# A change to a kernel

A Trainium2 kernel in raw Bass. Each change is traced through the code before it is run; then its result is given, and at the end why.

## The inputs

From the reference program:

~~~python
kernel_name = 'mk_hybrid_d1_jaxref_r8_083d00'
~~~

The reference program's inputs, by name, type and shape:

~~~text
L0_attn_a_x: float32 [32, 256, 128]
L0_attn_a_rel_pos: float32 [16, 256]
L0_attn_a_in_proj_w: float32 [384, 128]
L0_attn_a_in_proj_b: float32 [384]
L0_attn_a_out_w: float32 [128, 128]
L0_attn_a_out_b: float32 [128]
L0_attn_a_w1: float32 [512, 128]
L0_attn_a_b1: float32 [512]
L0_attn_a_w2: float32 [128, 512]
L0_attn_a_b2: float32 [128]
L0_attn_a_ln1_g: float32 [128]
L0_attn_a_ln1_b: float32 [128]
L0_attn_a_ln2_g: float32 [128]
L0_attn_a_ln2_b: float32 [128]
L0_attn_b_Wz: float32 [128, 128]
L0_attn_b_bz: float32 [128]
L0_attn_b_Wh: float32 [128, 128]
L0_attn_b_bh: float32 [128]
L0_attn_b_gamma: float32 [128]
L0_attn_b_beta: float32 [128]
L0_ffn_router_w: float32 [8, 128]
L0_ffn_gate_w: float32 [8, 128, 256]
L0_ffn_gate_b: float32 [8, 256]
L0_ffn_up_w: float32 [8, 128, 256]
L0_ffn_up_b: float32 [8, 256]
L0_ffn_down_w: float32 [8, 256, 128]
L0_ffn_down_b: float32 [8, 128]
~~~

## The kernel

This version passes the check below. Parts that the changes do not touch are left out, as marked.

~~~python
import concourse.bass as bass
from concourse import mybir
from contextlib import ExitStack, contextmanager
F32 = mybir.dt.float32
F32R = mybir.dt.float32r
BF16 = mybir.dt.bfloat16
F16 = mybir.dt.float16
I32 = mybir.dt.int32
U32 = mybir.dt.uint32
ALU = mybir.AluOpType
ACT = mybir.ActivationFunctionType
AXX = mybir.AxisListType.X
P = 128
# ... lines 14 to 17 left out
        self.engine, self.semaphore, self.base, self.n = engine, semaphore, 0, 0
# ... lines 19 to 28 left out
def moments(nc, ch, stats, mom):
    ch.mark(nc.vector.tensor_tensor(mom[:, 0, :], stats[:, :, 1], stats[:, :, 4], ALU.add))
    ch.mark(nc.vector.tensor_tensor(mom[:, 1, :], stats[:, :, 1], stats[:, :, 4], ALU.subtract))
    ch.step(nc.vector.tensor_tensor(mom[:, 2, :], stats[:, :, 2], stats[:, :, 5], ALU.add))
    ch.mark(nc.vector.tensor_scalar(mom[:, 0, :], mom[:, 0, :], 0.5, None, ALU.mult))
    ch.step(nc.vector.tensor_tensor(mom[:, 1, :], mom[:, 1, :], mom[:, 1, :], ALU.mult))
    ch.step(nc.vector.scalar_tensor_tensor(mom[:, 3, :], mom[:, 2, :], 4.0 / P, mom[:, 1, :], ALU.mult, ALU.add))
# ... lines 36 to 45 left out
class Shapes:
    def __init__(self, x, rel_pos, w1, gate_w):
        self.B, self.S, self.E = x.shape
# ... lines 49 to 51 left out
        self.NE, _, self.EF = gate_w.shape
# ... lines 53 to 62 left out
def build(nc, ins, out):
    s = Shapes(ins["L0_attn_a_x"], ins["L0_attn_a_rel_pos"], ins["L0_attn_a_w1"], ins["L0_ffn_gate_w"])
    assert s.E == P and s.QT == 2 and s.H == 16 and s.HD == 8 and s.NE == 8
    with ExitStack() as kept:
        xres = kept.enter_context(nc.sbuf_tensor("xres", [P, s.TILES, s.E], F32))
        ident = kept.enter_context(nc.sbuf_tensor("ident", [P, P], F32))
# ... lines 69 to 75 left out
        z = {name: kept.enter_context(nc.sbuf_tensor(name, shape, F32)) for name, shape in (
            ("wz", [P, s.E]), ("wh", [P, s.E]), ("z_cols", [P, 3]), ("gamma", [P, 2, s.E]), ("beta", [P, 2, s.E]))}
        region = Region(kept.enter_context(nc.sbuf_tensor("region", [P, s.REGION], F32)),
                        kept.enter_context(nc.sbuf_tensor("region_r", [P, s.REGION_R], F32R)))
# ... lines 80 to 83 left out
        with ExitStack() as mem:
            attention(nc, mem, s, ins, xres, ident, identb, w, z, region, shares[0], slots_dram, pads_dram)
        run_dispatched(nc, s, "first_", ident, w, slots_dram, choice_dram)
        recurrence(nc, s, ins, xres, ident, w, z, shares, slots_dram, pads_dram, choice_dram)
        run_dispatched(nc, s, "second_", ident, w, slots_dram, choice_dram)
        combine(nc, s, xres, shares[1], choice_dram, out)
class Region:
    def __init__(self, words, words_r):
        self.words = {F32: words, F32R: words_r}
    def user(self):
        taken = {F32: 0, F32R: 0}
        def part(n, dt=F32):
            at = taken[dt]
            taken[dt] += n
            assert taken[dt] <= self.words[dt].shape[1]
            return self.words[dt][:, at:at + n]
        return part
class Dispatch:
    def __init__(self, nc, ctx, s, tag, w, share):
        self.nc, self.s, self.w, self.share, self.last = nc, s, w, share, 0
        def sb(name, shape, dt=F32):
            return ctx.enter_context(nc.sbuf_tensor(tag + name, shape, dt))
# ... lines 106 to 117 left out
        self.last = ch.mark(op)
# ... lines 119 to 133 left out
    def members(self, ch):
        ch.wait(self.last)
        return self.nc.vector.tensor_tensor(self.member[:], self.hot[:, 0], self.hot[:, 1], ALU.add)
# ... lines 137 to 139 left out
    def shares(self, ch, ex):
        V, share, den, second = self.nc.vector, self.share, self.den, ex[:, :, 1]
        ch.step(V.reduce_sum(self.sums[:], ex, AXX))
        ch.step(V.tensor_scalar(den[:], self.sums[:], 1e-9, 1.0, ALU.mult, ALU.add))
        ch.step(V.tensor_tensor(den[:], den[:], second, ALU.add))
        ch.step(V.reciprocal(share[:, 0, :], den[:]))
        return V.tensor_tensor(share[:, 1, :], second, share[:, 0, :], ALU.mult)
# ... lines 147 to 154 left out
    def add_base(self, ch, ranks):
        ch.wait(self.last)
        self.then(ch, self.nc.vector.tensor_tensor(self.pos[:], ranks[:, 0:4 * self.s.NE].rearrange("p (t e) -> p t e", e=self.s.NE),
                                                   self.per_expert(self.base[:]), ALU.add))
        ch.wait(self.last)
    def move_base(self, ranks):
        return self.nc.vector.tensor_tensor(self.base[:], self.base[:], ranks[:, 4 * self.s.NE:5 * self.s.NE], ALU.add)
    def spread_places(self, ch):
        self.then(ch, self.nc.vector.tensor_tensor(
            self.prod[:].rearrange("p k t e -> p k (t e)"), self.hot[:].rearrange("p k t e -> p k (t e)"),
            self.pos[:].rearrange("p (a t) e -> p a (t e)", a=1).broadcast_to([P, 2, 4 * self.s.NE]), ALU.mult))
# ... lines 166 to 169 left out
        E = self.s.E
# ... lines 171 to 178 left out
def slot_tables(nc, ctx, s, tag, w):
    def sb(name, shape, dt=F32):
        return ctx.enter_context(nc.sbuf_tensor(tag + name, shape, dt))
    NE, ST, V = s.NE, s.SLOTS, nc.vector
    count, tiles_i, tiles_f = sb("t_count", [P, NE]), sb("t_tiles_i", [P, NE], I32), sb("t_tiles_f", [P, NE])
    ends, unit, ge = sb("t_ends", [P, NE]), sb("t_unit", [P, NE]), sb("t_ge", [1, ST, NE])
    ex_f, st_f, ex_w, ex_h = sb("t_ex", [1, ST]), sb("t_st", [1, ST]), sb("t_ex_w", [1, ST // 4]), sb("t_ex_h", [1, ST // 4])
    def per_slot(x):
        return x.rearrange("p (t a) -> p t a", a=1).broadcast_to([1, ST, NE])
    def across(x):
        return x.rearrange("p (a e) -> p a e", a=1).broadcast_to([1, ST, NE])
    def make(ch):
# ... lines 191 to 194 left out
        ch.step(V.tensor_scalar(tiles_i[:], count[:], float(s.Q - 1), None, ALU.add))
        ch.step(V.tensor_scalar(tiles_i[:], tiles_i[:], 8, None, ALU.arith_shift_right))
        ch.step(V.tensor_copy(tiles_f[:], tiles_i[:]))
        ch.step(V.tensor_tensor_scan(ends[:], unit[:], tiles_f[:], 0.0, ALU.mult, ALU.add))
        ch.step(V.tensor_tensor(ge[:], per_slot(tilesf), across(ends[0:1, :]), ALU.is_ge))
        ch.step(V.reduce_sum(ex_f[:], ge[:], AXX))
        ch.step(V.tensor_tensor(ge[:], ge[:], across(tiles_f[0:1, :]), ALU.mult))
        ch.step(V.reduce_sum(st_f[:], ge[:], AXX))
        ch.step(V.tensor_tensor(st_f[:], tilesf, st_f[:], ALU.subtract))
        ch.step(V.scalar_tensor_tensor(st_f[:], ex_f[:], float(s.CAP // s.Q), st_f[:], ALU.mult, ALU.add))
        ch.step(V.tensor_scalar(st_f[:], st_f[:], float(s.Q), None, ALU.mult))
# ... lines 206 to 208 left out
        ch.step(V.tensor_tensor(fours, fours, w["bits"][:].rearrange("p (a u) -> p a u", a=1).broadcast_to([1, ST // 4, 4]), ALU.mult))
        ch.step(V.reduce_sum(ex_w[:], fours, AXX))
        ch.step(V.tensor_copy(ex_h[:], ex_w[:]))
        ch.step(V.scalar_tensor_tensor(ex_w[:, 0:ST // 4 - 1], ex_h[:, 1:ST // 4], float(NE ** 4), ex_h[:, 0:ST // 4 - 1],
                                       ALU.mult, ALU.add))
        return V.tensor_copy(w["expert"][:], ex_w[:])
    return make
def attention(nc, ctx, s, ins, xres, ident, identb, w, z, region, share, slots_dram, pads_dram):
    H, HD, FF, B = s.H, s.HD, s.FF, s.B
    LANE = 32
    PAIRS = H // 2
    SLOTS = LANE // HD
    VW = 32
# ... lines 222 to 226 left out
    def sb(name, shape, dt=F32):
        return ctx.enter_context(nc.sbuf_tensor(name, shape, dt))
    def sem(name):
        return ctx.enter_context(nc.semaphore(name))
# ... lines 231 to 261 left out
    with ExitStack() as c2:
        def sb2(name, shape, dt=F32):
            return c2.enter_context(nc.sbuf_tensor(name, shape, dt))
        def sem2(name):
            return c2.enter_context(nc.semaphore(name))
# ... lines 267 to 279 left out
        pb = [c2.enter_context(nc.psum_tensor(f"pb{i}", [P, 512], F32)) for i in range(4)]
        scratch = nc.dram_tensor("rel_padded", (H, 3 * P), F32, kind="Internal").ap()
        hankel = bass.AP(tensor=scratch.tensor, offset=0, ap=[[1, P], [3 * P, H], [1, 2 * P]])
# ... lines 283 to 293 left out
        def row(name):
            t = ins[name]
            return bass.AP(tensor=t.tensor, offset=t.offset, ap=[[0, P], [1, t.shape[0]]])
        inb_dram = ins["L0_attn_a_in_proj_b"]
        def spread_col(c):
            return bass.AP(tensor=inb_dram.tensor, offset=inb_dram.offset + c * s.E,
                           ap=[[HD, 4], [1, HD], [4 * HD, 4], [1, 1]])
        with nc.Block() as block:
# ... lines 302 to 318 left out
            def _(act):
# ... lines 320 to 332 left out
                for dst, src in loads:
                    act.dma_start(dst, src).then_inc(loaded, 16)
# ... lines 335 to 337 left out
                for j in range(PAIRS):
                    act.wait_ge(bias_taken, j + 1)
                    if j in ON_DVE:
                        nc.scalar.copy(biasb[:, 2 * j:2 * j + 2, :], bias32[:, plain(j), 0:2 * P])
                        nc.scalar.copy(bias32[:, plain(j), 2 * P:BK], bias32[:, plain(j), 0:P])
                    else:
                        nc.scalar.copy(biasb[:, 2 * j:2 * j + 2, :], biashi[:, parts(j), 0:2 * P].bitcast(F32))
                        nc.scalar.copy(biashi[:, parts(j), 2 * P:BK], biashi[:, parts(j), 0:P].bitcast(F32))
                        nc.scalar.copy(biaslo[:, parts(j), 2 * P:BK], biaslo[:, parts(j), 0:P].bitcast(F32))
                act.wait_ge(loaded, 16 * (len(loads) + 2))
            @block.gpsimd
            def _(pool):
                ch = Chain(pool, gchain)
                nc.gpsimd.memset(relpad[:], MASKED).then_inc(padded, 1)
                ch.step(nc.gpsimd.memset(ident[:], 0.0))
                ch.step(nc.gpsimd.affine_select(out=ident[:], in_=ident[:], compare_op=ALU.not_equal, fill=1.0,
# ... lines 354 to 362 left out
                def count(dst, pattern, base, per_partition):
                    return nc.gpsimd.iota(dst, pattern=pattern, base=base, channel_multiplier=per_partition,
# ... lines 365 to 379 left out
            def _(dve):
                ch = Chain(dve, vchain)
                dve.wait_ge(filled, 1)
                ch.step(nc.vector.tensor_copy(identb[:], ident[:]))
                ch.step(nc.vector.tensor_copy(identr[:], ident[:]))
# ... lines 385 to 395 left out
                for n in range(RING):
                    for j in range(4):
                        nc.vector.tensor_scalar(qs[n][:, j, 0:P], ones[:], 0.0, None, ALU.mult)
                        nc.vector.tensor_scalar(qs[n][:, j, P:2 * P], ones[:], 0.0, None, ALU.mult)
# ... lines 400 to 417 left out
                ch.step(nc.vector.tensor_tensor(bvcol[:], pw[0][:, FF // P + 2:FF // P + 3], inbcol[:, 2:3], ALU.add))
                nc.vector.tensor_scalar(bvrows[:], ones[:], bvcol[:], None, ALU.mult).then_inc(taken, 1)
                ch.step(nc.vector.tensor_tensor(bqk[:], pw[0][:, FF // P:FF // P + 2], inbcol[:, 0:2], ALU.add))
                ch.step(nc.vector.tensor_scalar(bqk[:, 0:1], bqk[:, 0:1], HD ** -0.5, None, ALU.mult))
                ch.step(nc.vector.tensor_tensor(b1[:], pw[0][:, 0:FF // P], b1ld[:], ALU.add))
                ch.step(nc.vector.tensor_scalar(wqkv[:], wqkv[:], gcol[:, 0:1], None, ALU.mult))
                ch.step(nc.vector.tensor_scalar(wqkv[:, 0:s.E], wqkv[:, 0:s.E], HD ** -0.5, None, ALU.mult))
                ch.step(nc.vector.tensor_scalar(w1[:], w1[:], gcol[:, 2:3], None, ALU.mult))
# ... lines 426 to 430 left out
                nc.vector.tensor_tensor(outb[:], outb[:], pw[3][:, 0:s.E], ALU.add)
# ... lines 432 to 435 left out
            def _(pe):
# ... lines 437 to 446 left out
                for c in range(4):
                    last = nc.tensor.transpose(pw[0][:, c * P:(c + 1) * P], wrow[:, c, :], ident[:])
                last.then_inc(full, 1)
                for c in range(4):
                    nc.tensor.transpose(pw[1][:, c * P:(c + 1) * P], wrow[:, 4 + c, :], ident[:])
                for c in range(4):
                    last = nc.tensor.transpose(pw[2][:, c * P:(c + 1) * P], w2row[:, c * P:(c + 1) * P], ident[:])
# ... lines 454 to 457 left out
                nc.tensor.transpose(pw[3][:, s.E:s.E + s.NE], rrow[:], ident[0:s.NE, 0:s.NE])
# ... lines 459 to 475 left out
    hi, lo = (part(4 * P, F32R).rearrange("p (c q) -> p c q", c=2) for _ in range(2))
# ... lines 477 to 491 left out
    later = ExpertWeights(nc, ctx, s, ins, ident, w, region)
# ... lines 493 to 504 left out
    hT = sb("hT", [P, FF // P, 2 * P])
    score_banks = ctx.enter_context(nc.psum_tensor("score_banks", [P, 2, 512], F32))
    max_banks = ctx.enter_context(nc.psum_tensor("max_banks", [P, 2, 512], F32))
    bankTW = ctx.enter_context(nc.psum_tensor("bankTW", [P, 2, 512], F32))
    bankO = ctx.enter_context(nc.psum_tensor("bankO", [P, 2, 512], F32))
    def bankT(lo=0, hi=512):
        return bankTW[:, 0, lo:hi]
    def bankW(lo=0, hi=512):
        return bankTW[:, 1, lo:hi]
# ... lines 514 to 534 left out
    def uses_of(order, b):
        return [u for u, at in order.items() if exists(b - at) and (u != "rank" or (b - at) % 2 == 1)]
# ... lines 537 to 562 left out
    def tiles(b):
        return xres[:, bass.ds(2 * b, 2), :]
    def tile(b, t):
        return xres[:, bass.ds(2 * b + t, 1), :].rearrange("p a e -> p (a e)")
    with nc.Block() as block:
        @block.tensor
        def _(pe):
# ... lines 570 to 577 left out
            def norm_T(c):
# ... lines 579 to 582 left out
                for t in range(2):
                    last = nc.tensor.transpose(bankW(t * P, (t + 1) * P), xn[:, t, :], ident[:])
# ... lines 585 to 600 left out
            def max_T(c, n):
# ... lines 602 to 605 left out
                nc.tensor.transpose(bankTW[0:H, 0, 0:P], mx[:, n, :, 2], ident[:])
                nc.tensor.transpose(bankTW[0:H, 0, P:2 * P], mq[:], ident[:]).then_inc(T_full, 1)
# ... lines 608 to 658 left out
            def weigh(c, n, g):
# ... lines 660 to 666 left out
                lo = (g % 2) * 2 * P
                for kt in range(2):
                    for i in range(4):
                        h = 4 * g + i
                        out, cols = (lo, slice(0, 2 * P)) if kt == 0 else (lo + P, slice(2 * P, BK))
                        last = nc.tensor.matmul(bankO[VW * i:VW * (i + 1), g // 2, out:lo + 2 * P], vaug[:, n, kt, h, :],
# ... lines 673 to 675 left out
            def turn(c):
# ... lines 677 to 680 left out
                for g in range(QUADS):
                    lo = (g % 2) * 2 * P
                    last = nc.tensor.transpose(bankT(g * P, (g + 1) * P), outT[:, g // 2, lo:lo + P], ident[:])
                last.then_inc(T_full, 1)
                takeW("ot", c)
                for g in range(QUADS):
                    lo = (g % 2) * 2 * P + P
                    last = nc.tensor.transpose(bankW(g * P, (g + 1) * P), outT[:, g // 2, lo:lo + P], ident[:])
                last.then_inc(W_full, 1)
            def out_T(c):
# ... lines 691 to 694 left out
                for t in range(2):
                    last = nc.tensor.transpose(bankT(t * P, (t + 1) * P), onrm[:, t, :], ident[:])
# ... lines 697 to 706 left out
            def mlp_T(c):
# ... lines 708 to 711 left out
                for t in range(2):
                    last = nc.tensor.transpose(bankT(t * P, (t + 1) * P), xm[:, t, :], ident[:])
# ... lines 714 to 738 left out
            def mlp_down(c, t):
# ... lines 740 to 744 left out
                for f in range(FF // P):
                    last = nc.tensor.matmul(bankW(t * P, (t + 1) * P), hT[:, f, t * P:(t + 1) * P], w2[:, f, :],
# ... lines 747 to 749 left out
            def row_T(c):
# ... lines 751 to 754 left out
                for t in range(2):
                    last = nc.tensor.transpose(bankT(t * P, (t + 1) * P), d.rows[:, c % DEPTH, t, 0:s.E], ident[:])
# ... lines 757 to 815 left out
        def _(dve):
# ... lines 817 to 826 left out
            def norm_moments(c, n):
# ... lines 828 to 834 left out
                nc.vector.tensor_scalar(arg[:, 0, :], mv[:, n, :, 1], 1.0, EPS, ALU.mult, ALU.add)
                nc.vector.tensor_scalar(arg[:, 1, :], mv[:, n, :, 1], 1.0 + EPS, EPS * EPS, ALU.mult, ALU.add).then_inc(arg1_ready, 1)
            def take_q(c):
# ... lines 838 to 840 left out
                nc.vector.scalar_tensor_tensor(lo[:, 0, :], bankT(0, 2 * P), bqk[:, 0:1], hi[:, 0, :].bitcast(F32),
                                               ALU.add, ALU.subtract).then_inc(T_free, 1)
            def take_k(c):
# ... lines 844 to 846 left out
                nc.vector.scalar_tensor_tensor(lo[:, 1, :], bankW(0, 2 * P), bqk[:, 1:2], hi[:, 1, :].bitcast(F32),
                                               ALU.add, ALU.subtract).then_inc(W_free, 1)
# ... lines 849 to 862 left out
            def take_max(c):
# ... lines 864 to 866 left out
                nc.vector.scalar_tensor_tensor(maxlo[:], bankTW[0:H, 0, 0:2 * P], -1.0, maxhi[:].bitcast(F32),
                                               ALU.mult, ALU.subtract).then_inc(T_free, 1)
            def add_mask(c, j):
# ... lines 870 to 877 left out
                nc.vector.tensor_tensor(ebuf[:, half_of_ebuf(c, j), :, :], score_banks[:, :, 0:BK], bias32[:, plain(j), :],
                                        ALU.add).then_inc(scores_free, 1)
            def normalise(c):
# ... lines 881 to 884 left out
                turned = bankTW[:].rearrange("p t (h c) -> p (t h) c", c=VW)
                ch.step(nc.vector.reciprocal(rden[:], turned[:, :, HD:HD + 1]))
                for t, free in ((0, T_free), (1, W_free)):
                    nc.vector.tensor_tensor(onrm[:, t, :].rearrange("p (h d) -> p h d", d=HD), turned[:, t * H:(t + 1) * H, 0:HD],
                                            rden[:, t * H:(t + 1) * H, :].broadcast_to([P, H, HD]), ALU.mult).then_inc(free, 1)
            def second_norm(c, n):
# ... lines 891 to 897 left out
                nc.vector.tensor_tensor(y1[:].rearrange("p t e -> p (t e)"), bankW(0, 2 * P),
                                        xlb[:, n, :, :].rearrange("p t e -> p (t e)"), ALU.add).then_inc(W_free, 1)
# ... lines 900 to 903 left out
            def second_moments(c):
# ... lines 905 to 911 left out
                nc.vector.tensor_scalar(arg2[:], mv2[:, :, 1], 1.0, EPS, ALU.mult, ALU.add).then_inc(arg2_ready, 1)
            def finish(c):
# ... lines 914 to 917 left out
                nc.vector.tensor_tensor(tiles(c).rearrange("p t e -> p (t e)"), bankW(0, 2 * P),
                                        ysum[:].rearrange("p t e -> p (t e)"), ALU.add).then_inc(W_free, 1)
# ... lines 920 to 932 left out
            def row_moments(c):
# ... lines 934 to 939 left out
                nc.vector.tensor_scalar(arg3[:], mv3[:, :, 1], 1.0, EPS, ALU.mult, ALU.add).then_inc(arg3_ready, 1)
# ... lines 941 to 1030 left out
            ch.step(nc.vector.tensor_scalar(z["z_cols"][:, 2:3], z["z_cols"][:, 0:1], -1.0, None, ALU.mult))
            ch.wait(ch.base + ch.n)
        @block.scalar
        def _(act):
            def take_norm(c):
# ... lines 1036 to 1038 left out
                nc.scalar.copy(xnT[:], bankW(0, 2 * P)).then_inc(W_free, 1)
            def take_upper_q(c):
# ... lines 1041 to 1045 left out
                nc.scalar.activation(hi[:, 0, :], bankT(0, 2 * P), ACT.Identity, bias=bqk[:, 0:1]).then_inc(hi_ready, 1)
            def take_values(c):
# ... lines 1048 to 1052 left out
                nc.scalar.copy(vaug[:, c % RING, :, :, 0:HD], bankW(2 * P, 4 * P).rearrange("p (t h d) -> p t h d", t=2, d=HD))
            def take_upper_k(c):
                if not exists(c):
                    return
                nc.scalar.activation(hi[:, 1, :], bankW(0, 2 * P), ACT.Identity, bias=bqk[:, 1:2]).then_inc(hi_ready, 1)
# ... lines 1058 to 1075 left out
            def take_O(c, half):
# ... lines 1077 to 1081 left out
                nc.scalar.copy(outT[:, half, :], bankO[:, half, :]).then_inc(O_taken, 1)
            def take_xmT(c):
# ... lines 1084 to 1089 left out
                nc.scalar.copy(xmhi[:], bankT(0, 2 * P)).then_inc(xm_high, 1)
            def take_up_0(c):
# ... lines 1092 to 1094 left out
                for f in range(2):
                    last = nc.scalar.activation(hT[:, f, :], bankW(f * 2 * P, (f + 1) * 2 * P), ACT.Relu,
                                                bias=b1[:, f:f + 1])
                last.then_inc(W_free, 1)
            def take_up_1(c):
# ... lines 1100 to 1102 left out
                for f in range(2):
                    last = nc.scalar.activation(hT[:, 2 + f, :], bankT(f * 2 * P, (f + 1) * 2 * P), ACT.Relu,
                                                bias=b1[:, 2 + f:3 + f])
                last.then_inc(T_free, 1)
            def take_oT(c):
# ... lines 1108 to 1110 left out
                nc.scalar.copy(oT[:], bankT(0, 2 * P)).then_inc(T_free, 1)
            def take_rowT(c):
# ... lines 1113 to 1117 left out
                nc.scalar.copy(dT[:], bankT(0, 2 * P)).then_inc(T_free, 1)
            def take_logits(c):
# ... lines 1120 to 1124 left out
                nc.scalar.copy(d.logits[:, c % 2 * 2:c % 2 * 2 + 2, :].rearrange("p t e -> p (t e)"),
# ... lines 1126 to 1157 left out
        def _(sp):
            def spread_slot(n, src, c, slot):
                dst = (qs, ks)[c][n]
                sp.dma_start(dst[slot:P:SLOTS, :, :].bitcast(F32), src[:, c, :].bitcast(F32)).then_inc(spread, 16)
            def spread_projected(c, n):
# ... lines 1163 to 1166 left out
                for part in range(2):
                    sp.wait_ge(hi_ready, 2 * c + 1 + part)
                    for slot in UPPER[part]:
                        spread_slot(n, hi, part, slot)
                sp.dma_start(qs[n][SLOTS - 1:P:LANE // 2, :, :].bitcast(F32), zeros[:]).then_inc(spread, 16)
                sp.wait_ge(T_free, useT("project", c) + 1)
                spread_slot(n, lo, 0, LOWER[0])
                sp.wait_ge(W_free, useW("project", c) + 1)
                spread_slot(n, lo, 1, LOWER[1])
# ... lines 1176 to 1190 left out
            for dst, name in ((z["wz"][:], "Wz"), (z["wh"][:], "Wh")):
                sp.dma_start(dst, ins["L0_attn_b_" + name]).then_inc(z_loaded, 16)
            for k, name in enumerate(("bz", "bh")):
                sp.dma_start(z["z_cols"][:, k:k + 1], ins["L0_attn_b_" + name].rearrange("(p a) -> p a", a=1)).then_inc(z_loaded, 16)
            for name in ("gamma", "beta"):
                v = ins["L0_attn_b_" + name]
                for t in range(2):
                    sp.dma_start(z[name][:, t, :], bass.AP(tensor=v.tensor, offset=v.offset, ap=[[0, P], [1, s.E]])).then_inc(z_loaded, 16)
# ... lines 1199 to 1206 left out
        def _(pool):
# ... lines 1208 to 1217 left out
            def norm_apply(c, n):
# ... lines 1219 to 1223 left out
                for t in range(2):
                    last = nc.gpsimd.tensor_scalar(xn[:, t, :], tile(c, t), mv[:, n, t, 0:1], rs[:, n, 1, t:t + 1],
                                                   ALU.subtract, ALU.mult)
                last.then_inc(xn_ready, 1)
            def normed_input(c, n):
# ... lines 1229 to 1232 left out
                for t in range(2):
                    last = nc.gpsimd.tensor_scalar(xlb[:, n, t, :], tile(c, t), mv[:, n, t, 0:1], rs[:, n, 0, t:t + 1],
                                                   ALU.subtract, ALU.mult)
                last.then_inc(xl_ready, 1)
            def normed(c, n):
# ... lines 1238 to 1240 left out
                for t in range(2):
                    last = nc.gpsimd.tensor_tensor(xlb[:, n, t, :], xlb[:, n, t, :], outb[:], ALU.add)
# ... lines 1243 to 1248 left out
            def second_apply(c):
# ... lines 1250 to 1254 left out
                for t in range(2):
                    last = nc.gpsimd.tensor_scalar(xm[:, t, :], y1[:, t, :], mv2[:, t, 0:1], rs2[:, t:t + 1],
                                                   ALU.subtract, ALU.mult)
                last.then_inc(xm_ready, 1)
            def biased_input(c):
# ... lines 1260 to 1263 left out
                for t in range(2):
                    last = ch.mark(nc.gpsimd.tensor_tensor(xb2[:, t, :], tile(c, t), b2[:], ALU.add))
                ch.wait(last)
            def residuals(c):
# ... lines 1268 to 1272 left out
                nc.gpsimd.tensor_tensor(ysum[:].rearrange("p t e -> p (t e)"), y1[:].rearrange("p t e -> p (t e)"),
                                        xb2[:].rearrange("p t e -> p (t e)"), ALU.add).then_inc(ysum_ready, 1)
# ... lines 1275 to 1281 left out
            def row_apply(c):
# ... lines 1283 to 1291 left out
                for t in range(2):
                    last = nc.gpsimd.tensor_scalar(d.rows[:, c % DEPTH, t, 0:s.E], tile(c, t), mv3[:, t, 0:1], rs3[:, t:t + 1],
                                                   ALU.subtract, ALU.mult)
# ... lines 1295 to 1301 left out
            def scatter(c, k, t):
# ... lines 1303 to 1309 left out
                pool.indirect_dma_start(
                    slots_dram, bass.IndirectOffsetOnAxis(ap=d.index[:, m % 2, k, t:t + 1], axis=0),
# ... lines 1312 to 1322 left out
                second_root(b - 1)
                second_apply(b - 1)
                biased_input(b - 1)
                relabel(b - 6)
                scatter(b - 5, 0, 0)
                scatter(b - 6, 1, 0)
                residuals(b - 1)
                normed(b, n)
                scatter(b - 5, 0, 1)
                scatter(b - 6, 1, 1)
                normed_input(b + 2, before)
            for b in BODIES:
                body(b, b % RING)
                if b == -2:
                    pool.wait_ge(pads_left, 16)
                    nc.gpsimd.tensor_copy(pad_labels, pad_f[:, 2 * s.NE:4 * s.NE]).then_inc(pads_made, 1)
class ExpertWeights:
    def __init__(self, nc, ctx, s, ins, ident, w, region):
        self.nc, self.s, self.ins, self.ident, self.w = nc, s, ins, ident, w
        NE, EF, E = s.NE, s.EF, s.E
        NF = self.NF = EF // P
        part = region.user()
        w["hi"], w["lo"] = (part(NE * 2 * EF, F32R).rearrange("p (e f) -> p e f", e=NE) for _ in range(2))
        w["down"] = part(NE * NF * E).rearrange("p (e c d) -> p e c d", e=NE, c=NF)
        w["downb"] = part(NE * E).rearrange("p (e d) -> p e d", e=NE)
        w["bias"] = part(NE * 2 * NF).rearrange("p (e k) -> p e k", e=NE)
        self.raw = part(NE * 2 * EF).rearrange("p (e f) -> p e f", e=NE)
        self.braw = part(2 * EF)
        self.loaded, self.small, self.turned = (
            ctx.enter_context(nc.semaphore(n)) for n in ("experts_loaded", "biases_loaded", "biases_turned"))
    def load(self, sp):
        ins, w, NE, EF, E = self.ins, self.w, self.s.NE, self.s.EF, self.s.E
        downb = ins["L0_ffn_down_b"]
        sp.dma_start(self.braw[0:NE, 0:EF], ins["L0_ffn_gate_b"]).then_inc(self.small, 16)
        sp.dma_start(self.braw[0:NE, EF:2 * EF], ins["L0_ffn_up_b"]).then_inc(self.small, 16)
        sp.dma_start(self.raw[:, :, 0:EF], ins["L0_ffn_gate_w"].rearrange("e d f -> d e f")).then_inc(self.loaded, 16)
        sp.dma_start(self.raw[:, :, EF:2 * EF], ins["L0_ffn_up_w"].rearrange("e d f -> d e f")).then_inc(self.loaded, 16)
        sp.dma_start(w["downb"], bass.AP(tensor=downb.tensor, offset=downb.offset, ap=[[0, P], [E, NE], [1, E]])).then_inc(self.loaded, 16)
        sp.dma_start(w["down"], ins["L0_ffn_down_w"].rearrange("e (c p) d -> p e c d", p=P)).then_inc(self.loaded, 16)
    def turn_biases(self, pe, bank):
        NE = self.s.NE
        pe.wait_ge(self.small, 32)
        for k in range(2 * self.NF):
            last = self.nc.tensor.transpose(bank[:, k * NE:(k + 1) * NE], self.braw[0:NE, k * P:(k + 1) * P], self.ident[0:NE, 0:NE])
        last.then_inc(self.turned, 1)
    def take_biases(self, dve, bank):
        NE = self.s.NE
        dve.wait_ge(self.turned, 1)
        self.nc.vector.tensor_copy(self.w["bias"], bank[:, 0:2 * self.NF * NE].rearrange("p (k e) -> p e k", e=NE))
    def split(self, dve, ch):
        w = self.w
        dve.wait_ge(self.loaded, 64)
        for e in range(self.s.NE):
            ch.step(self.nc.vector.tensor_copy(w["hi"][:, e, :], self.raw[:, e, :]))
            last = ch.mark(self.nc.vector.tensor_tensor(w["lo"][:, e, :], self.raw[:, e, :], w["hi"][:, e, :].bitcast(F32), ALU.subtract))
        ch.wait(last)
def pad_rows(engine, s, w, slots_dram, pads_dram, experts, padded):
    for e in experts:
        first = engine.value_load(w["pad_at"][0:1, e:e + 1], min_val=0, max_val=s.NE * s.CAP - s.Q)
        engine.dma_start(slots_dram[bass.ds(first, s.Q), :], pads_dram[e * s.Q:(e + 1) * s.Q, :]).then_inc(padded, 16)
def run_dispatched(nc, s, tag, ident, w, slots_dram, choice_dram):
    NE, EF, E, ST = s.NE, s.EF, s.E, s.SLOTS
    NF = EF // P
    G = 8
    expert = w["expert"]
    assert ST % 8 == 0 and NE == 8 and NF == 2
    with phase(nc) as (ctx, new_sem):
        def sb(name, shape, dt=F32):
            return ctx.enter_context(nc.sbuf_tensor(tag + name, shape, dt))
        def sem(name):
            return new_sem(tag + name)
# ... lines 1394 to 1402 stand in the diff
        bx, bgu, by = pb("bx", 2), pb("bgu", 4), pb("by", 2)
        arrived = [sem(f"rows_arrived{i}") for i in range(G)]
        stored = [sem(f"rows_stored{i}") for i in range(4)]
# ... lines 1406 to 1411 stand in the diff
            return lambda j: (word >> (3 * (j - 4 * k))) & (NE - 1)
        with nc.Block() as block:
            @block.gpsimd
            def _(pool):
                for i in range(ST):
                    pool.wait_ge(y_done, i + 1)
                    for t in range(2):
                        pool.indirect_dma_start(
                            choice_dram, bass.IndirectOffsetOnAxis(ap=xg[:, i % G, t, E:E + 1].bitcast(I32), axis=0),
                            yo[:, i % 4, t, :], None,
                        ).then_inc(stored[i % 4], 16)
            @block.tensor
            def _(pe):
                def transpose_x(i):
                    pe.wait_ge(arrived[i % G], 16 * (i // G + 1))
# ... lines 1427 to 1436 stand in the diff
                    for f in range(NF):
                        if i >= 2:
                            pe.wait_ge(hid_done, i * NF + (f + 1 - 2 * NF))
# ... lines 1440 to 1448 stand in the diff
                    if i >= 2:
# ... lines 1450 to 1463 stand in the diff
                        gate_up(i - 1)
                down(ST - 3, e(ST - 3))
                gate_up(ST - 1)
                down(ST - 2, e(ST - 2))
                down(ST - 1, e(ST - 1))
            @block.scalar
# ... lines 1470 to 1499 stand in the diff
                    if i >= 4:
# ... lines 1501 to 1511 stand in the diff
                        dve.wait_ge(y_full, i - 3)
# ... lines 1513 to 1538 stand in the diff
                    if i >= G:
                        sp.wait_ge(xT_full, i - G + 1)
                        sp.wait_ge(stored[i % 4], 32 * (i // 4 - 1))
                    first = sp.value_load(w["table"][0:1, i:i + 1], min_val=0, max_val=s.NE * s.CAP + (s.NE - 1) * s.Q)
                    sp.dma_start(xg[:, i % G, :, :].rearrange("p t c -> p (t c)"),
                                 slots_dram[bass.ds(first, s.Q), :].rearrange("(p t) c -> p (t c)", p=P)
                                 ).then_inc(arrived[i % G], 16)
                for q in range(4):
                    sp.wait_ge(stored[q], 32 * ST // 4)
def combine(nc, s, xres, share, choice_dram, out):
    E, TILES, N = s.E, s.TILES, s.N
    C, U = 4, 4
    CHUNKS = TILES // C
    with phase(nc) as (ctx, sem):
        rows = ctx.enter_context(nc.sbuf_tensor("c_rows", [P, U, C // 2, 2, 2, E], F32))
        loaded = [sem(f"c_loaded{i}") for i in range(U)]
        half, added, sent = sem("c_half"), sem("c_added"), sem("c_sent")
        out_tiles = out.rearrange("b (t p) e -> p (b t) e", p=P)
        with nc.Block() as block:
            @block.sync
            def _(sp):
                def load(c, q):
                    sp.dma_start(rows[:, q].rearrange("p b k t e -> p b (k t e)"),
                                 choice_dram[bass.ds(c * (2 * C * P), 2 * C * P), :].rearrange("(b p r) e -> p b (r e)", p=P, r=4)
                                 ).then_inc(loaded[q], 16)
                for q in range(U):
                    load(q, q)
                with sp.Fori(1, CHUNKS // U) as it:
                    for q in range(U):
                        sp.wait_ge(added, it * U + q - U + 1)
                        load(it * U + q, q)
            @block.vector
            def _(dve):
                with dve.Fori(0, CHUNKS // U) as it:
                    for q in range(U):
                        c = it * U + q
                        dve.wait_ge(loaded[q], it * 16 + 16)
                        for k in range(2):
                            if k == 1:
                                dve.wait_ge(half, c + 1)
                            for t in range(C):
                                x = xres[:, bass.ds(c * C + t, 1), :].rearrange("p a e -> p (a e)")
                                last = nc.vector.scalar_tensor_tensor(x, rows[:, q, t // 2, k, t % 2, :], share[:, k, bass.ds(c * C + t, 1)], x,
                                                                      ALU.mult, ALU.add)
                            last.then_inc((half, added)[k], 1)
            @block.scalar
            def _(act):
                with act.Fori(0, CHUNKS) as c:
                    act.wait_ge(added, c + 1)
                    act.dma_start(out_tiles[:, bass.ds(c * C, C), :], xres[:, bass.ds(c * C, C), :]).then_inc(sent, 16)
                act.wait_ge(sent, 16 * CHUNKS)
def recurrence(nc, s, ins, xres, ident, w, consts, shares, slots_dram, pads_dram, choice_dram):
    E, B, S, NE = s.E, s.B, s.S, s.NE
    share = shares[0]
    DEPTH = s.DEPTH
    with phase(nc) as (ctx, sem):
        def sb(name, shape, dt=F32):
            return ctx.enter_context(nc.sbuf_tensor(name, shape, dt))
        rows = sb("z_rows", [P, 2, 2, 2, E])
        arrived = [sem(f"z_arrived{i}") for i in range(2)]
        first_added, added = sem("z_first_added"), sem("z_added")
        wz, wh, cols, gamma, beta = (consts[n] for n in ("wz", "wh", "z_cols", "gamma", "beta"))
        half = sb("z_half", [P, 6])
        stats, mv = sb("z_stats", [P, 2, 6, 6]), sb("z_mv", [P, 2, 6, 2])
        arg, rs = sb("z_arg", [P, 2, 6]), sb("z_rs", [P, 2, 6])
        shift, dT = sb("z_shift", [P, 2, 6]), sb("z_dT", [P, 2 * P])
        d = Dispatch(nc, ctx, s, "z_", w, shares[1])
        tables = slot_tables(nc, ctx, s, "second_", w)
        xl = sb("z_xl", [P, 3, 2, E])
        xT = sb("z_xT", [P, 2, 2 * P])
        keep, z, sg = sb("z_keep", [P, 2, S]), sb("z_gate", [P, 2, S]), sb("z_sig", [P, 2, S])
        relu, val, hs = sb("z_relu", [P, 2, S]), sb("z_val", [P, S]), sb("z_h", [P, 2, S])
        nh = sb("z_nh", [P, 2, E])
        bx = [ctx.enter_context(nc.psum_tensor(f"zx{i}", [P, 512], F32)) for i in range(2)]
# ... lines 1613 to 1659 left out
        with nc.Block() as block:
            @block.vector
            def _(dve):
                ch = Chain(dve, chain)
                def combine_rows(b, q):
                    dve.wait_ge(arrived[q], 16 * (b // 2 + 1))
                    for k in range(2):
                        for t in range(2):
                            if k == 1:
                                dve.wait_ge(first_added, b * 2 + t + 1)
                            nc.vector.scalar_tensor_tensor(
                                tile(b, t), rows[:, q, k, t, :], share[:, k, 2 * b + t:2 * b + t + 1], tile(b, t), ALU.mult, ALU.add
                            ).then_inc((first_added, added)[k], 1)
                def statistics(i, q):
# ... lines 1674 to 1692 left out
                    nc.vector.tensor_scalar(arg[:, q, :], mv[:, q, :, 1], 1.0, EPS, ALU.mult, ALU.add).then_inc(ready, 1)
                def shifts(i, q):
                    dve.wait_ge(rooted, i + 1)
                    nc.vector.scalar_tensor_tensor(shift[:, q, :], mv[:, q, :, 0], -1.0, rs[:, q, :], ALU.mult, ALU.mult
                                                   ).then_inc(shifted, 1)
                def scan(b, q):
                    dve.wait_ge(gates, b + 1)
                    ch.step(nc.vector.scalar_tensor_tensor(relu[:, q, :], sg[:, q, :], 0.5, relu[:, q, :], ALU.min, ALU.add))
                    ch.step(nc.vector.tensor_tensor(val[:], z[:, q, :], relu[:, q, :], ALU.mult))
                    nc.vector.tensor_tensor_scan(hs[:, q, :], keep[:, q, :], val[:], 0.0, ALU.mult, ALU.add).then_inc(scanned, 1)
                def finish(b, q):
                    dve.wait_ge(out_normed, b + 1)
                    ch.step(nc.vector.tensor_tensor(flat(nh[:]), flat(zn[:, q, :, :]), flat(gamma[:]), ALU.mult))
                    last = nc.vector.tensor_tensor(tiles(b), flat(nh[:]), bh[q][:, 2 * P:4 * P], ALU.add)
# ... lines 1707 to 1751 left out
            def _(pool):
                ch = Chain(pool, gchain)
                pool.wait_ge(halves, 1)
                def scatter(m, k):
# ... lines 1756 to 1761 left out
                    for t in range(4):
                        pool.indirect_dma_start(
                            slots_dram, bass.IndirectOffsetOnAxis(ap=d.index[:, m % 2, k, t:t + 1], axis=0),
# ... lines 1765 to 1776 left out
            def _(pe):
                def turn_input(b, q):
                    pe.wait_ge(normed, b + 1)
                    for t in range(2):
                        last = nc.tensor.transpose(bx[q][:, t * P:(t + 1) * P], xl[:, b % 3, t, :], ident[:])
                    last.then_inc(x_full, 1)
                def gates_of(b, q):
# ... lines 1784 to 1787 left out
                    nc.tensor.matmul(bk[q][:, S:2 * S], wh[:], xT[:, q, :], start=True, stop=True).then_inc(k_full, 1)
                def back(b, q):
                    if b >= 2:
                        pe.wait_ge(done, b - 1)
                    for k, x in enumerate((tiles(b), flat(xl[:, b % 3, :, :]), flat(beta[:]))):
                        nc.tensor.matmul(bh[q][:, 2 * P:4 * P], ident[:], x, start=(k == 0), stop=(k == 2))
                    pe.wait_ge(scanned, b + 1)
                    for t in range(2):
                        last = nc.tensor.transpose(bh[q][:, t * P:(t + 1) * P], hs[:, q, t * P:(t + 1) * P], ident[:])
                    last.then_inc(h_full, 1)
                def turn(b):
# ... lines 1799 to 1801 left out
                    for t in range(2):
                        last = nc.tensor.transpose(bd[:, t * P:(t + 1) * P], d.rows[:, b % DEPTH, t, 0:E], ident[:])
                    last.then_inc(d_x_full, 1)
                def router(b, ranked):
# ... lines 1806 to 1810 left out
                    for t in range(2):
                        at = (2 * (b % 2) + t) * NE
                        last = nc.tensor.matmul(br[:, at:at + NE], dT[:, t * P:(t + 1) * P], w["router"][:], start=True, stop=True)
# ... lines 1814 to 1833 left out
            def _(act):
# ... lines 1835 to 1842 left out
                def take_x(b, q):
# ... lines 1844 to 1846 left out
                    nc.scalar.copy(xT[:, q, :], bx[q][:, 0:2 * P]).then_inc(x_taken, 1)
# ... lines 1848 to 1855 left out
                def take_logits(b):
# ... lines 1857 to 1859 left out
                    at = 2 * (b % 2)
                    nc.scalar.copy(d.logits[:, at:at + 2, :].rearrange("p t e -> p (t e)"), br[:, at * NE:(at + 2) * NE]
# ... lines 1862 to 1880 left out
                def take(b):
# ... lines 1882 to 1884 left out
                    nc.scalar.copy(dT[:], bd[:, 0:2 * P]).then_inc(d_x_taken, 1)
                nc.scalar.activation(z[:, 0, 0:1], ident[:, 0:1], ACT.Sigmoid)
# ... lines 1887 to 1942 left out
~~~

## The check

Each version is built for the chip and then run in the instruction-level simulator with its race detector on. The run must end, and the outputs must be finite and agree with the reference within bounds. A version can fail by a data race, a semaphore race, a deadlock, NaN or inf, wrong values, a read of memory that it has not written, or a refusal by the build. The simulator fills memory that was never written with NaN and refuses most reads of bytes that still belong to an earlier tile.

## Change 1, to the kernel above

~~~diff
--- before.py
+++ after.py
@@ -1394,9 +1394,10 @@
         def pb(name, n):
             return [ctx.enter_context(nc.psum_tensor(f"{tag}{name}{i}", [P, 512], F32)) for i in range(n)]
         xg = sb("xg", [P, G, 2, s.ROW])
-        xhi, xlo = sb("xhi", [P, 2, 2 * P], F32R), sb("xlo", [P, 2, 2 * P], F32R)
-        whi, wlo = sb("whi", [P, 2, 2 * EF], F32R), sb("wlo", [P, 2, 2 * EF], F32R)
-        act_ = sb("silu", [P, 2, 2 * P])
+        R = 3
+        xhi, xlo = sb("xhi", [P, R, 2 * P], F32R), sb("xlo", [P, R, 2 * P], F32R)
+        whi, wlo = sb("whi", [P, R, 2 * EF], F32R), sb("wlo", [P, R, 2 * EF], F32R)
+        act_ = sb("silu", [P, 2, NF, 2 * P])
         biases = sb("biases", [P, 4, 2 * NF])
         hT = sb("hT", [P, 4, NF, 2 * P])
         yo = sb("yo", [P, 4, 2, E])
@@ -1406,6 +1407,10 @@
         xT_full, hi_done, lo_done, gu_full, silu_done, hid_done, y_full, y_done, b_ready, wh_ready, wl_ready = (
             sem("xT_full"), sem("hi_done"), sem("lo_done"), sem("gu_full"), sem("silu_done"), sem("hid_done"),
             sem("y_full"), sem("y_done"), sem("biases_ready"), sem("upper_weights_ready"), sem("lower_weights_ready"))
+        def turned(i):
+            return bx[i % 2][:, 0:2 * P]
+        def summed(i):
+            return by[i % 2][:, 0:2 * E]
         def experts_around(engine, i):
             k = max(i // 4 - 1, 0)
             word = engine.value_load(expert[0:1, k:k + 1], min_val=0, max_val=NE ** 8 - 1)
@@ -1427,10 +1432,10 @@
                     if i >= 2:
                         pe.wait_ge(lo_done, i - 1)
                     for t in range(2):
-                        last = nc.tensor.transpose(bx[i % 2][:, t * P:(t + 1) * P], xg[:, i % G, t, 0:E], ident[:])
+                        last = nc.tensor.transpose(turned(i)[:, t * P:(t + 1) * P], xg[:, i % G, t, 0:E], ident[:])
                     last.then_inc(xT_full, 1)
                 def gate_up(i):
-                    wh, wl = whi[:, i % 2, :], wlo[:, i % 2, :]
+                    wh, wl = whi[:, i % R, :], wlo[:, i % R, :]
                     pe.wait_ge(wh_ready, i + 1)
                     pe.wait_ge(wl_ready, i + 1)
                     pe.wait_ge(lo_done, i + 1)
@@ -1440,9 +1445,9 @@
                         for k in range(2):
                             at = slice(k * EF + f * P, k * EF + (f + 1) * P)
                             dst = bgu[i % 2 * NF + f][:, k * 2 * P:(k + 1) * 2 * P]
-                            nc.tensor.matmul(dst, wh[:, at], xhi[:, i % 2, :], start=True, stop=False)
-                            nc.tensor.matmul(dst, wl[:, at], xhi[:, i % 2, :], start=False, stop=False)
-                            last = nc.tensor.matmul(dst, wh[:, at], xlo[:, i % 2, :], start=False, stop=True)
+                            nc.tensor.matmul(dst, wh[:, at], xhi[:, i % R, :], start=True, stop=False)
+                            nc.tensor.matmul(dst, wl[:, at], xhi[:, i % R, :], start=False, stop=False)
+                            last = nc.tensor.matmul(dst, wh[:, at], xlo[:, i % R, :], start=False, stop=True)
                         last.then_inc(gu_full, 1)
                 def down(i, e):
                     pe.wait_ge(hid_done, i * NF + NF)
@@ -1450,14 +1455,16 @@
                         pe.wait_ge(y_done, i - 1)
                     for t in range(2):
                         for f in range(NF):
-                            last = nc.tensor.matmul(by[i % 2][:, t * E:(t + 1) * E], hT[:, i % 4, f, t * P:(t + 1) * P],
+                            last = nc.tensor.matmul(summed(i)[:, t * E:(t + 1) * E], hT[:, i % 4, f, t * P:(t + 1) * P],
                                                     w["down"][:, bass.ds(e, 1), f, :].rearrange("p a d -> p (a d)"),
                                                     start=(f == 0), stop=(f == NF - 1))
                     last.then_inc(y_full, 1)
+                transpose_x(0)
                 for i in range(ST):
                     if i % 4 == 0:
                         e = experts_around(pe, i)
-                    transpose_x(i)
+                    if i + 1 < ST:
+                        transpose_x(i + 1)
                     if i >= 3:
                         down(i - 3, e(i - 3))
                     if i >= 1:
@@ -1470,30 +1477,30 @@
             def _(act):
                 def high(i):
                     act.wait_ge(xT_full, i + 1)
-                    if i >= 2:
-                        act.wait_ge(gu_full, i * NF - 2)
-                    nc.scalar.copy(xhi[:, i % 2, :], bx[i % 2][:, 0:2 * P]).then_inc(hi_done, 1)
+                    if i >= R:
+                        act.wait_ge(gu_full, (i - R + 1) * NF)
+                    nc.scalar.copy(xhi[:, i % R, :], turned(i)).then_inc(hi_done, 1)
                 def upper_weights(i, e):
-                    if i >= 2:
-                        act.wait_ge(gu_full, i * NF - 2)
-                    nc.scalar.copy(whi[:, i % 2, :], w["hi"][:, bass.ds(e, 1), :].rearrange("p a f -> p (a f)")).then_inc(wh_ready, 1)
+                    if i >= R:
+                        act.wait_ge(gu_full, (i - R + 1) * NF)
+                    nc.scalar.copy(whi[:, i % R, :], w["hi"][:, bass.ds(e, 1), :].rearrange("p a f -> p (a f)")).then_inc(wh_ready, 1)
                 def silu(i):
                     act.wait_ge(b_ready, i + 1)
                     for f in range(NF):
                         act.wait_ge(gu_full, i * NF + f + 1)
-                        if i >= 1:
-                            act.wait_ge(hid_done, i * NF + (f + 1 - NF))
-                        nc.scalar.activation(act_[:, f, :], bgu[i % 2 * NF + f][:, 0:2 * P], ACT.Silu,
+                        if i >= 2:
+                            act.wait_ge(hid_done, i * NF + (f + 1 - 2 * NF))
+                        nc.scalar.activation(act_[:, i % 2, f, :], bgu[i % 2 * NF + f][:, 0:2 * P], ACT.Silu,
                                              bias=biases[:, i % 4, f:f + 1]).then_inc(silu_done, 1)
-                nc.scalar.activation(act_[:, 0, 0:1], ident[:, 0:1], ACT.Silu)
-                for i in range(ST):
-                    if i % 4 == 0:
-                        e = experts_around(act, i)
-                    upper_weights(i, e(i))
-                    high(i)
-                    if i >= 1:
-                        silu(i - 1)
-                silu(ST - 1)
+                nc.scalar.activation(act_[:, 0, 0, 0:1], ident[:, 0:1], ACT.Silu)
+                for i in range(ST + 2):
+                    if i < ST:
+                        if i % 4 == 0:
+                            e = experts_around(act, i)
+                        upper_weights(i, e(i))
+                        high(i)
+                    if i >= 2:
+                        silu(i - 2)
             @block.vector
             def _(dve):
                 def low(i, e):
@@ -1501,11 +1508,11 @@
                         dve.wait_ge(hid_done, i * NF + (NF - 4 * NF))
                     nc.vector.tensor_copy(biases[:, i % 4, :], w["bias"][:, bass.ds(e, 1), :].rearrange("p a f -> p (a f)")
                                           ).then_inc(b_ready, 1)
-                    if i >= 2:
-                        dve.wait_ge(gu_full, i * NF - 2)
-                    nc.vector.tensor_copy(wlo[:, i % 2, :], w["lo"][:, bass.ds(e, 1), :].rearrange("p a f -> p (a f)")).then_inc(wl_ready, 1)
+                    if i >= R:
+                        dve.wait_ge(gu_full, (i - R + 1) * NF)
+                    nc.vector.tensor_copy(wlo[:, i % R, :], w["lo"][:, bass.ds(e, 1), :].rearrange("p a f -> p (a f)")).then_inc(wl_ready, 1)
                     dve.wait_ge(hi_done, i + 1)
-                    nc.vector.tensor_tensor(xlo[:, i % 2, :], bx[i % 2][:, 0:2 * P], xhi[:, i % 2, :].bitcast(F32),
+                    nc.vector.tensor_tensor(xlo[:, i % R, :], turned(i), xhi[:, i % R, :].bitcast(F32),
                                             ALU.subtract).then_inc(lo_done, 1)
                 def hidden(i):
                     if i >= 4:
@@ -1513,26 +1520,23 @@
                     for f in range(NF):
                         dve.wait_ge(silu_done, i * NF + f + 1)
                         nc.vector.scalar_tensor_tensor(hT[:, i % 4, f, :], bgu[i % 2 * NF + f][:, 2 * P:4 * P],
-                                                       biases[:, i % 4, NF + f:NF + f + 1], act_[:, f, :], ALU.add, ALU.mult
+                                                       biases[:, i % 4, NF + f:NF + f + 1], act_[:, i % 2, f, :], ALU.add, ALU.mult
                                                        ).then_inc(hid_done, 1)
                 def take_y(i, e):
                     dve.wait_ge(y_full, i + 1)
                     if i >= 4:
                         dve.wait_ge(stored[i % 4], 32 * (i // 4))
-                    nc.vector.tensor_tensor(yo[:, i % 4, :, :], by[i % 2][:, 0:2 * E].rearrange("p (t d) -> p t d", d=E),
+                    nc.vector.tensor_tensor(yo[:, i % 4, :, :], summed(i).rearrange("p (t d) -> p t d", d=E),
                                             w["downb"][:, bass.ds(e, 1), :].broadcast_to([P, 2, E]), ALU.add).then_inc(y_done, 1)
-                for i in range(ST):
-                    if i % 4 == 0:
+                for i in range(ST + 4):
+                    if i % 4 == 0 and i < ST + 1:
                         e = experts_around(dve, i)
-                    low(i, e(i))
-                    if i >= 3:
-                        take_y(i - 3, e(i - 3))
-                    if i >= 1:
-                        hidden(i - 1)
-                take_y(ST - 3, e(ST - 3))
-                hidden(ST - 1)
-                take_y(ST - 2, e(ST - 2))
-                take_y(ST - 1, e(ST - 1))
+                    if 3 <= i < ST + 3:
+                        hidden(i - 3)
+                    if i < ST:
+                        low(i, e(i))
+                    if i >= 4:
+                        take_y(i - 4, e(i - 4))
             @block.sync
             def _(sp):
                 for i in range(ST):
~~~

### Trace

1. Hunks in order.
- Buffers: `xhi`, `xlo`, `whi`, `wlo` go from 2 to `R = 3` slots; `act_` becomes [P, 2, NF, 2P].
- `turned(i)` and `summed(i)` name `bx[i % 2][:, 0:256]` and `by[i % 2][:, 0:256]`, the same PSUM bytes as before.
- PE `transpose_x`, `gate_up`, `down`: the new names and `i % R`; waits unchanged.
- PE loop: `transpose_x(0)` first, then `transpose_x(i + 1)` in trip i.
- ACT: `gu_full` waits become `(i - R + 1) * NF` from i = 3; `silu` writes `act_[:, i % 2, f]`, waits `hid_done >= 2i + f - 3` from i = 2, and lags two trips.
- DVE `low`: the same `gu_full` wait and `i % R`; `hidden` reads `act_[:, i % 2, f]`; trip i runs `hidden(i - 3)`, `low(i)`, `take_y(i - 4)`; `experts_around` is also called at i = ST.

2. Counters, with NF = 2. After item j: `xT_full`, `hi_done`, `lo_done`, `wh_ready`, `wl_ready`, `b_ready`, `y_full`, `y_done` stand at j + 1; `gu_full`, `silu_done`, `hid_done` at 2j + 2. Below T is `transpose_x`, GU `gate_up`, D `down`, U `upper_weights`, Hi `high`, S `silu`, L `low`, Hd `hidden`, Y `take_y`.

3. Streams.
- PE: T0; T1; T2 GU0; T3 GU1; T4 D0 GU2; T5 D1 GU3; T6 D2 GU4. Trip i is T(i+1), D(i-3), GU(i-1).
- ACT: U0 Hi0; U1 Hi1; U2 Hi2 S0; U3 Hi3 S1; U4 Hi4 S2.
- DVE: L0; L1; L2; Hd0 L3; Hd1 L4 Y0; Hd2 L5 Y1; Hd3 L6 Y2.

4. Do the first trips block? T2 waits `lo_done >= 1`: L0 needs Hi0, which needs T0. GU0 needs U0 and L0. T3 needs L1, GU1 needs L1 and U1. Hi2 needs T2, then S0 needs `gu_full >= 1, 2` and `b_ready >= 1`. T4 waits `lo_done >= 3`: L2 needs Hi2 only. Hd0 needs S0. D0 waits `hid_done >= 2`, given by Hd0. U3 and Hi3 wait `gu_full >= 2` (GU0) and T3; L3 follows. GU2 waits `hid_done >= 4 + f - 3`, that is 1 and 2, given by Hd0. All of these are met.

5. Is there a cycle in a middle trip? PE trip 5 is T6, D2, GU4.
- T6 waits `lo_done >= 5`, L4. On DVE, L4 follows Hd1, which needs S1, GU1 and `y_full` only from i = 4. L4 needs `hid_done >= 2`, `gu_full >= 4` (GU1) and Hi4, which needs T4 and GU1.
- D2 waits `hid_done >= 6`, Hd2, in DVE trip 5, behind Y0 (D0) and needing S2. S2 sits after Hi4 and needs GU2, issued in PE trip 3. D2 also waits `y_done >= 1`, Y0.
- GU4 needs L4 and `hid_done >= 5, 6`, Hd2.
In general PE trip i needs L(i-1), Hd(i-3) and Y(i-5). Hd(i-3) needs S(i-3) in ACT trip i-1, behind Hi(i-1), so T(i-1), GU(i-4), GU(i-3). It needs `y_full >= i - 6`, D(i-7). The DVE work ahead of it, Y(i-5), needs D(i-5) from PE trip i-2. Every PE instruction named lies in an earlier trip.

6. Do the load and store queues close a cycle? T(i+1) waits for `arrived`, whose load waits `xT_full >= i - 6` and `stored[(i+1) % 4] >= 32 * ((i+1) // 4 - 1)`, the scatter of item i - 7. That scatter needs Y(i-7), in DVE trip i-3, which step 5 shows done. Y(j) waits for the scatter of item j - 4, which needs only Y(j-4). The earlier transpose therefore finds its rows.

7. The tail. PE trip ST-1 skips the transpose and runs D(ST-4), GU(ST-2); then D(ST-3), GU(ST-1), D(ST-2), D(ST-1). D(ST-3) needs Hd(ST-3), DVE trip ST, needing S(ST-3), ACT trip ST-1, and Y(ST-5), DVE trip ST-1. GU(ST-1) needs L(ST-1) and Hd(ST-3). S(ST-2), S(ST-1) run in ACT trips ST, ST+1. D(ST-1) needs Hd(ST-1), trip ST+2, behind Y(ST-3), and `y_done >= ST - 2`, the same Y(ST-3). Y(ST-2) and Y(ST-1) follow. `hidden` covers 0..ST-1, `take_y` 0..ST-1, so `stored[q]` reaches `32 * ST // 4`.

8. Slot reuse in the rings of three. Slot i % 3 of `xhi`, `whi`, `wlo` was last read by GU(i-3), finished at `gu_full = 2(i-3) + 2 = (i - 2) * 2`, which is the new wait. For i = 3 it is 2, raised by the last matmul of GU0; the Trainium skill, "PSUM — Partial Sum Buffer", states that matmuls complete in program order, so the earlier ones are covered. `xlo` is written in L(i) after the same wait. `xhi` slot i % 3 is also read by L(i-3): Hi(i) waits `xT_full >= i + 1`, and T(i) waited `lo_done >= i - 1`, past L(i-2).

9. `act_` and `bgu`. S(i, f) overwrites the slot read by Hd(i-2, f), which ends at `2(i-2) + f + 1 = 2i + f - 3`, the value waited for. Hd(i, f) reads after `silu_done >= 2i + f + 1`. The warm-up write to `act_[:, 0, 0, 0:1]` precedes S0 on ACT, with S0 behind several waits, and S0 rewrites that element before Hd0 reads it. Bank `bgu[i % 2 * 2 + f]` passes PE, ACT, DVE, then PE again under `hid_done >= 2i + f - 3`; one engine holds it at a time.

10. `bx`, `by`, `biases`, `hT`. T(i) overwrites the bank after L(i-2), which came after Hi(i-2) through `hi_done`. D(i) waits Y(i-2). `biases[:, i % 4]` is rewritten in L(i) after `hid_done >= 2i - 6`, the end of Hd(i-4), which follows S(i-4). L(i) comes directly after Hd(i-3), which reads slot (i+1) % 4, another slot. Hd(j) reads its bias after `silu_done`, and S(j) waited `b_ready >= j + 1`. `hT[:, i % 4]` is guarded by `y_full >= i - 3`.

11. Expert indices. For a call at i ≥ 4, k = i/4 - 1 and the shift is `3 * (j - 4k)`, valid for j in i-4..i+3, eight fields of the word. DVE trip i = 4 uses e(4) and e(0): shifts 12 and 0. Trip 7 uses e(7), e(3): 21 and 9. Trip 8 reloads with k = 1 and e(4) has shift 0. At i = ST, k = ST/4 - 1 is the last word, a word the earlier version never read. Is it written? `V.tensor_copy(ex_h[:], ex_w[:])` and the combine over `0:ST // 4 - 1` leave the last `ex_w` entry as its four-field sum, and `V.tensor_copy(w["expert"][:], ex_w[:])` copies all entries. Its fields 0..3 are the experts of ST-4..ST-1, exactly what Y(ST-4)..Y(ST-1) take. PE and ACT indices are unchanged.

12. Space. Growth per partition: 1 KiB each for `xhi`, `xlo`; EF = 256 gives 2 KiB each for `whi`, `wlo`; 2 KiB for `act_`; 8 KiB in all. `s.REGION` and `s.TILES` are left out, so the total cannot be formed. PSUM stays at 8 banks. Operand types and engines are unchanged.

13. Weighing. The streams have no cycle in the first, middle or last trips, and each slot reuse is matched by its count. The riskiest new access is the `act_` slot rewritten two items later, closed by `act.wait_ge(hid_done, i * NF + (f + 1 - 2 * NF))`; next is the last expert word, written by the copy of `ex_w[:]`. The open risk is the extra 8 KiB of SBUF. The version is expected to pass.

Verdict before the run: it passes the check (chance of passing: 85 in 100).

### Result

The version passed the check.

## Why change 1 passed

A near version failed with a data race:

~~~text
PsumBankConflict: PSUM bank conflict (core 0): PE WRITE(first_bx0) and the earlier DVE READ(first_bx0) both use PSUM bank 0, partitions 0-31, and nothing orders them: the earlier instruction is DVE instruction #1732 and engine PE is only synchronized with DVE instructions through #1729.
Prior Instruction I-21207 : DVE TensorTensor wait:S[first_hi_done]>=1 out=[dt.float32r@first_xlo_set:[[768, 128], [1, 256]]] in=[dt.float32@first_bx0_set:[[512, 128], [1, 256]], dt.float32@first_xhi_set:[[768, 128], [1, 256]]] op=AluOpType.subtract  update:S[first_lo_done]++1
[cut]
~~~

From that version to this one:

~~~diff
--- before.py
+++ after.py
@@ -1409,7 +1409,7 @@
             sem("y_full"), sem("y_done"), sem("biases_ready"), sem("upper_weights_ready"), sem("lower_weights_ready"))
         def turned(i):
-            return bx[i % 2][:, i // 2 % 2 * 2 * P:(i // 2 % 2 + 1) * 2 * P]
+            return bx[i % 2][:, 0:2 * P]
         def summed(i):
-            return by[i % 2][:, i // 2 % 2 * 2 * E:(i // 2 % 2 + 1) * 2 * E]
+            return by[i % 2][:, 0:2 * E]
         def experts_around(engine, i):
             k = max(i // 4 - 1, 0)
@@ -1430,6 +1430,6 @@
                 def transpose_x(i):
                     pe.wait_ge(arrived[i % G], 16 * (i // G + 1))
-                    if i >= 4:
-                        pe.wait_ge(lo_done, i - 3)
+                    if i >= 2:
+                        pe.wait_ge(lo_done, i - 1)
                     for t in range(2):
                         last = nc.tensor.transpose(turned(i)[:, t * P:(t + 1) * P], xg[:, i % G, t, 0:E], ident[:])
@@ -1452,6 +1452,6 @@
                 def down(i, e):
                     pe.wait_ge(hid_done, i * NF + NF)
-                    if i >= 4:
-                        pe.wait_ge(y_done, i - 3)
+                    if i >= 2:
+                        pe.wait_ge(y_done, i - 1)
                     for t in range(2):
                         for f in range(NF):
~~~

The tightest place is the reuse of the two `bx` banks, since `transpose_x(i + 1)` now runs a trip earlier. Items i and i - 2 share `bx[i % 2]`. The line `pe.wait_ge(lo_done, i - 1)` from `i >= 2` holds PE until `low(i - 2)` has read the bank, and that read waited on `hi_done`, so ACT's copy is done too.

The near version gave `turned(i)` alternating halves of the bank and waited only `lo_done >= i - 3` from `i >= 4`. There `transpose_x(2)` writes columns 256 to 511 of `bx[0]` with no `lo_done` wait, while `low(0)` reads columns 0 to 255. The message shows that read: I-21207 waits `first_hi_done>=1`, reads `first_bx0` and raises `first_lo_done`. The PE instruction is cut, but the code fixes it as a transpose of item 2: `transpose_x(0)` is ordered before that read through `xT_full` and `hi_done`, and every write to `bx[0]` after item 2 stands behind the wait `lo_done >= 1` in `gate_up(0)`.

The rule is in the message and in the Trainium skill, "PSUM — Partial Sum Buffer": two engines must be ordered per bank and 32-partition quadrant, whatever their columns, and on trn2 a collision raises an error and corrupts reads. `pe.wait_ge(y_done, i - 1)` guards `by`, though here `pe.wait_ge(hid_done, i * NF + NF)` already covers it: `hidden(i)` comes after `take_y(i - 2)` on DVE. The simulator pass does not settle behaviour on the chip.

The trace in hindsight. Step 10 decided it: "T(i) overwrites the bank after L(i-2)", through `lo_done >= i - 1`. Steps 8 and 9 closed the rings of three and `act_`; their counts hold on recount.

Step 6 holds on recount, including "the scatter of item i - 7". For the load of item i + 1 the wait `32 * ((i+1) // 4 - 1)` covers item i + 1 - 8 = i - 7, so the figure stands; 

Step 11 rested on left-out lines: the shape of `w["expert"]` and the definition of `fours`. Step 12 took EF = 256 from `NF == 2` and left the SBUF total open. The pass settles both: the extra 8 KiB fits and the last expert word is written.

To carry over. When a pipeline is deepened or a PE write into PSUM is moved earlier, check that the write is ordered after the last ACT or DVE access to that bank in the same 32-partition quadrants, not only to the same columns; splitting a bank into column halves does not allow a looser wait.
